# A change to a kernel

A Trainium2 kernel in raw Bass. Each change is traced through the code before it is run; then its result is given, and at the end why.

## The inputs

From the reference program:

~~~python
kernel_name = 'mk_vit_tower_d1_tok_img768_r4_a4e7ed'
~~~

The reference program's inputs, by name, type and shape:

~~~text
x: float32 [16, 3, 64, 64]
L0_tok_W0: float32 [64, 48]
L0_tok_b0: float32 [64]
L0_tok_W1: float32 [64, 192]
L0_tok_b1: float32 [64]
L0_tok_W2: float32 [64, 768]
L0_tok_b2: float32 [64]
L0_tok_Wf: float32 [192, 192]
L0_tok_bf: float32 [192]
L0_tok_idx0: int32 [4096]
L0_tok_idx1: int32 [1024]
L0_tok_idx2: int32 [256]
L0_attn_w_qkv: float32 [192, 576]
L0_attn_w_out: float32 [192, 192]
L0_attn_b_out: float32 [192]
L0_attn_ln_g: float32 [192]
L0_attn_ln_b: float32 [192]
L0_ffn_Wr: float32 [16, 192]
L0_ffn_W1: float32 [16, 192, 768]
L0_ffn_b1: float32 [16, 768]
L0_ffn_W2: float32 [16, 768, 192]
L0_ffn_b2: float32 [16, 192]
~~~

## The kernel

This version passes the check below. Parts that the changes do not touch are left out, as marked.

~~~python
import concourse.bass as bass
from concourse import mybir
from contextlib import ExitStack
def vit_tower(nc, x0, x1, x2, w0t, w1t, w2t, b012, wft, bf, idx0, idx1, idx2, w_qkv, w_out, b_out, ln_g, ln_b,
              wrt, ew1, eb1, ew2, eb2, c_ident, c_tri, c_interp1, c_interp2, c_iota, out):
    fp32, bf16, i32, u32 = mybir.dt.float32, mybir.dt.bfloat16, mybir.dt.int32, mybir.dt.uint32
    ALU, ACT, AX = mybir.AluOpType, mybir.ActivationFunctionType, mybir.AxisListType
    ds = bass.ds
    P = 128
    B, T, E = out.shape
    TT = T // P
    NT = B * TT
    GP = 16
    C0, C1, C2 = (a.shape[1] // B for a in (x0, x1, x2))
    T1, T2 = idx1.shape[0] // GP, idx2.shape[0] // GP
    EM = w0t.shape[1]
    KH = E // 2
    HD, HEADS = 16, E // 16
    U, HU = 4, HEADS // 4
    HH = HEADS // 2
    G, GU = HEADS // 4, 4
    TURN, READY = (1, 0, 3, 2), (2, 4, 4)
    NPART = 3
    QPART, KPART = (0, 1, 2, 0, 1, 0), (0, 0, 0, 1, 1, 2)
    KS = len(QPART) * HD
    KM = KS + NPART
    X0, X1, X2 = GP * C0, GP * C1, GP * C2
# ... lines 28 to 35 stand in the diff
    TOPK = 2
    PAIRS = TOPK * NT
    NTILE = PAIRS + NE - 1
    SEEN = 11
    NEARLY = 15
    assert TOPK * TT * SEEN - (NE - 1) >= NEARLY and NEARLY % 3 == 0
    NREST = NTILE - NEARLY
    LATE = NTILE - 3 * NE // 8
    AHEAD = 2
    NLANE, BY3, SHIFT = NREST // 4, 171, 9
    assert all(n * BY3 >> SHIFT == n // 3 for n in range(P))
    SEG = P + NT * P
    RW, PR = E + 16, 16
    OFF = 2 * NT * P + P + 2 * P * PR
# ... lines 50 to 57 stand in the diff
    assert NK * RT == E and NK == 3
    NW = 3
    NTOK, FIRST = NT * P, NT * P + P
    bias_d = nc.dram_tensor("expert_biases", (NE, P, FC + E), fp32).ap()
    pair_d = nc.dram_tensor("pair_rows", (2 * OFF, E), fp32).ap()
    ctx = ExitStack()
    with ctx:
        def sb(name, shape, dt=fp32):
            return ctx.enter_context(nc.sbuf_tensor(name, shape, dt))
        def ps(name, shape):
            return ctx.enter_context(nc.psum_tensor(name, shape, fp32))
        def sem(name):
            return ctx.enter_context(nc.semaphore(name))
        ident = sb("ident", [P, P])
        ident16 = sb("ident16", [P, P], bf16)
        tri = sb("tri", [P, P])
        tri16 = sb("tri16", [P, P], bf16)
        ones16 = sb("ones16", [P, P], bf16)
        ones = sb("ones", [P, P])
        mhalf = sb("mhalf", [P, TT])
        epsc = sb("epsc", [P, TT])
# ... lines 79 to 85 stand in the diff
        bf_b = sb("bf_b", [P, E])
        wT = sb("wT", [EM, X2 + X1 + X0])
        w1f = sb("w1f", [KH, NX1, E])
        w0f = sb("w0f", [P, E])
        hbias = sb("hbias", [P, E])
        HF = P // 2
        hl = [sb(f"hl{p}", [P, T]) for p in range(2)]
        LV1 = [slice(p * HF, p * HF + T1) for p in range(2)]
        LV0 = [slice((1 - p) * HF, (1 - p) * HF + X0) for p in range(2)]
        LV2 = [slice((1 - p) * HF + X0, (1 - p) * HF + X0 + T2) for p in range(2)]
        wqkv = sb("wqkv", [KH, 2, 3 * E])
        wo = sb("wo", [KH + 1, 2, E])
        wr = sb("wr", [KH, 2, NE])
        lng_b = sb("lng_b", [P, E])
        lnb_b = sb("lnb_b", [P, E])
        i0 = sb("i0", [P, TT, GP], i32)
        i1 = sb("i1", [P, T1 * GP // P], i32)
        i2 = sb("i2", [P, T2 * GP // P], i32)
        n_shared, n_pixels = 17800, 5840
        shared = sb("shared", [P, n_shared])
        pixels = sb("pixels", [P, n_pixels])
        def carve(memory, size):
            at = [0]
            def part(shape, dt=fp32):
                n = 1
                for d in shape[1:]:
                    n *= d
                if dt == bf16:
                    n //= 2
                a = memory[0:shape[0], at[0]:at[0] + n]
                at[0] += n
                assert at[0] <= size
                if dt != fp32:
                    a = a.bitcast(dt)
                names = "abcd"[:len(shape) - 1]
                if len(shape) == 2:
                    return a
                return a.rearrange(f"p ({' '.join(names)}) -> p {' '.join(names)}",
                                   **dict(zip(names[1:], shape[2:])))
            return part
        early_pixels = carve(pixels, n_pixels)
# ... lines 127 to 133 stand in the diff
        st1 = sb("st1", [P, TT, 6])
        mv1 = sb("mv1", [P, TT, 2])
        rs1 = sb("rs1", [P, TT])
        var1 = sb("var1", [P, TT])
        xn1 = sb("xn1", [P, TT, E])
        early = carve(shared, n_shared)
# ... lines 140 to 147 stand in the diff
        qs.append(early([KM, HEADS, T], bf16))
        ks.append(early([KM, HEADS, T], bf16))
        pT = early([P, HEADS, 2 * T])
        N_QK1 = NPART * QC * T // 2 + QC * T + HEADS * T
        N_X2 = B // B2 * (2 * X2 + E) + 2 * TOPK * TT + 2 * PR
        v = [sb(f"v{p}", [P, TT, HEADS, 2 * HD]) for p in range(2)]
        negmax = sb("negmax", [P, TT, HEADS])
        nmr = sb("nmr", [P, 2, TT, HH])
        nm = sb("nm", [P, 2, TT, NPART, HH], bf16)
        nmT = sb("nmT", [NPART * HH, 2, T], bf16)
        x1T_ = [sb("x1T", [KH, 2, T])]
        LIVE = 2 * T + TT * (2 * NE + 16 + TOPK) + TT * NE // 2 + TOPK * TT * (2 * NE + 1)
        over_x2 = carve(shared, N_QK1 + N_X2)
        over_x2([P, N_QK1 + N_X2 - LIVE])
        x1T_.append(over_x2([KH, 2, T]))
        lm = over_x2([P, TT, NE + 8])
        ls = over_x2([P, TT, NE + TOPK])
        ix = over_x2([P, TT, 8], u32)
        hot = over_x2([P, TOPK, TT, NE])
        cnt = over_x2([P, TT, NE], bf16)
        prod = over_x2([P, TOPK, TT, NE])
# ... lines 169 to 179 stand in the diff
        onT = sb("onT", [KH + 1, 2 * T])
        yb = sb("yb", [P, TT, E])
        st2 = sb("st2", [P, TT, 6])
        mv2 = sb("mv2", [P, TT, 2])
        rs2 = sb("rs2", [P, TT])
        var2 = sb("var2", [P, TT])
        yn = sb("yn", [P, TT, E])
        yg = sb("yg", [P, TT, E])
        yl = sb("yl", [P, TT, E])
        st3 = sb("st3", [P, TT, 6])
        mv3 = sb("mv3", [P, TT, 2])
        rs3 = sb("rs3", [P, TT])
        var3 = sb("var3", [P, TT])
        xr = [sb(f"xr{p}", [P, TT, TOPK, RW]) for p in range(2)]
        padt = sb("padt", [P, PR, RW])
        x2T = sb("x2T", [KH, 2 * T])
# ... lines 196 to 207 left out
        b1r = sb("b1r", [NE, FF])
        b1T = sb("b1T", [P, NE, FC])
# ... lines 210 to 220 left out
        late = carve(pixels, n_pixels)
# ... lines 222 to 250 left out
        under_q0 = carve(shared, N_QK1 + N_X2 - LIVE)
        w1h = [under_q0([P, NK, FF // 2]) for w in range(NW)]
        w2b = [under_q0([P, FC, E]) for w in range(NW)]
        bias = [under_q0([P, FC + E]) for w in range(NW)]
        CT, NC = 4, NT // 4
        over_q1 = carve(shared, n_shared)
# ... lines 257 to 261 left out
        pair = [part[0:NC], part[NC:2 * NC]]
        BK = ps("BK", [P, 8, 512])
        S, ST, M0, M1 = BK[:, 0:HU, :], BK[:, HU:2 * HU, :], BK[:, 6, :], BK[:, 7, :]
        def own_bank(n, which):
            return which == 1 and isinstance(n, int) and n == 0
        H = [[BK[:, b + c // HC, c % HC * P:(c % HC + 1) * P] for c in range(FC)] for b in (0, 6, 4)]
        LO, HI = slice(0, RT), slice(RT, P)
        XT = BK[:, 2:4, 0:P].rearrange("p h (s t) -> p h s t", s=2)
        Y = [BK[:, 4 + h, 0:E] for h in range(2)]
        def hidden(t):
            if t < NEARLY:
                return H[2 if t == 1 else 0]
            return H[(t - NEARLY + 1) % 2]
        names = ("ld_const ld_fold ld_idx0 ld_idx1 ld_idx2 ga0 ga1 ga2 dve_init pool_init act_xs "
                 "pe_xT pe_h pe_x1T pe_q pe_k pe_v pe_s pe_nmT pe_st pe_pv "
# ... lines 277 to 283 stand in the diff
                 "out_done dve_lane st_bias m_b0 m_b1 m_b2 r_hot").split()
        s = {n: sem(n) for n in names}
        N_QK = 16 * (NPART + len(KPART))
        n_fold, n_const = 16 * 9, 16 * 13
        block = ctx.enter_context(nc.Block())
        LAST, DEFER = B - 1, 3
        def over_images(eng, step, low, high, first, drain=None):
            def present(i):
                return lambda d: 0 <= i + d < B
            def everywhere(d):
                return True
            for i in range(-high, first):
                step(i, i % 2, present(i))
            with eng.Fori(1, B // 2 - 2) as k:
                step(2 * k + first - 2, first % 2, everywhere)
# ... lines 299 to 310 left out
        def moe_loads(sp):
# ... lines 312 to 314 left out
            def rows(t):
# ... lines 316 to 346 left out
            rows(0)
            rows(1)
# ... lines 349 to 351 left out
            rows(2)
# ... lines 353 to 356 left out
            rows(3)
# ... lines 358 to 379 left out
            for c in range(NC):
                for k, row in ((0, 0), (1, FIRST)):
                    sp.dma_start(pair[k][c], pair_d[row:row + NTOK, :].rearrange("(p t) e -> p t e", t=NT)
# ... lines 383 to 412 left out
        def t_up(pe, t):
# ... lines 414 to 419 left out
            for c in range(HC):
                for k in range(NK):
                    for h, rows in enumerate((LO, HI)):
                        last = nc.tensor.matmul(hidden(t)[h * HC + c], w1h[w][rows, (k + h) % NK, c * P:(c + 1) * P],
                                                xtT[p][rows, k, :], start=(c == 0 and k == 0), stop=(k == NK - 1),
                                                skip_group_check=True)
            last.then_inc(s["m_s1"], 1)
        def t_down(pe, t):
# ... lines 428 to 431 left out
            if t >= LATE:
                nc.tensor.matmul(Y[0], ident[:, :], bias[w][:, FC:FC + E], start=True, stop=False)
                for c in range(FC):
                    last = nc.tensor.matmul(Y[0], hT[p][:, c * P:(c + 1) * P], w2b[w][:, c, :],
                                            start=False, stop=(c == FC - 1))
                last.then_inc(s["m_s2"], 1)
                return
            for c in range(FC):
                for h, rows in enumerate((LO, HI)):
                    last = nc.tensor.matmul(Y[h], hT[p][rows, c * P:(c + 1) * P], w2b[w][rows, c, :],
                                            start=(c == 0), stop=(c == FC - 1))
# ... lines 443 to 454 left out
        def t_gelu(act, t):
# ... lines 456 to 460 left out
            for c in range(FC):
                last = nc.scalar.activation(hT[p][:, c * P:(c + 1) * P], hidden(t)[c], ACT.Gelu, bias=bias[w][:, c:c + 1])
            last.then_inc(s["m_gelu"], 1)
        def late_across(act, t):
# ... lines 465 to 468 left out
            nc.scalar.activation(xtT[p][:, 0:2, :].rearrange("p s (h t) -> p s h t", h=2),
                                 XT[:, :, :, :].rearrange("p h s t -> p s h t"), ACT.Copy)
            nc.scalar.activation(xtT[p][LO, 2, :].rearrange("p (h t) -> p h t", h=2), XT[HI, :, 1, :], ACT.Copy)
            nc.scalar.activation(xtT[p][HI, 2, :].rearrange("p (h t) -> p h t", h=2), XT[LO, :, 0, :], ACT.Copy) \
                .then_inc(s["m_xT"], 1)
        def late_copied(act, t):
# ... lines 475 to 477 left out
            nc.scalar.activation(ysum[r][:, :], Y[0], ACT.Copy).then_inc(s["m_y"], 1)
# ... lines 479 to 515 left out
        def running(dve, first, a, b):
# ... lines 517 to 521 left out
            assert sh == NE == 2 * PAD
# ... lines 523 to 604 left out
        def t_biased(dve, t):
# ... lines 606 to 609 left out
            then(dve, V.tensor_tensor(ysum[r][:, :], Y[0], bias[w][:, FC:FC + E], ALU.add))
            V.tensor_tensor(ysum[r][:, :], Y[1], ysum[r][:, :], ALU.add).then_inc(s["m_y"], 1)
        def moe_vector(dve):
# ... lines 613 to 628 left out
            dve.wait_ge(s["pool_r"], B)
            dve.wait_ge(s["r_hot"], 2)
            for c in range(NC):
                dve.wait_ge(s[f"ld_p{c}"], 32)
                at = range(c * CT, (c + 1) * CT)
                for t in at:
                    last = V.scalar_tensor_tensor(hr[:, t, :], pair[0][c][:, t - c * CT, :], r_gate[0][:, t:t + 1],
# ... lines 636 to 638 left out
                for t in at:
                    last = V.scalar_tensor_tensor(hr[:, t, :], pair[1][c][:, t - c * CT, :], r_gate[1][:, t:t + 1],
# ... lines 641 to 644 left out
            nc.gpsimd.indirect_dma_start(pair_d, bass.IndirectOffsetOnAxis(t_dst[:, t:t + 1], 0),
                                         ysum[t % NB][:, :], None).then_inc(s[f"m_sc{t % NB}"], 16)
        def t_fetch(pool, t):
            if t == NEARLY:
                pool.wait_ge(s["r_tab"], 1)
                for p in range(2):
                    pool.wait_ge(s[f"st_id{p}"], 16 * TOPK * TT * B // 2 + 16)
            pool.wait_ge(s["m_xT"], t - NB + 1)
            at = pool.value_load(rowi[0:1, t:t + 1], min_val=0, max_val=NE * SEG + P * PR - P)
            nc.gpsimd.dma_start(xt[t % NB][:, :], slot_d[ds(at, P), :]).then_inc(s[f"m_f{t % NB}"], 16)
        def moe_gpsimd(pool):
            for t in range(NEARLY - 5, NTILE):
                if t + 5 < NTILE:
                    t_fetch(pool, t + 5)
                t_place(pool, t)
# ... lines 660 to 666 stand in the diff
                (w2s[:, :, :], w2t.rearrange("(c p) e -> p c e", p=P)),
                (w1s[:, :, :], w1t.rearrange("(c p) e -> p c e", p=KH)),
                (w0s[:, :], w0t),
                (wf[:, :, :], wft.rearrange("(l e) n -> e l n", l=3)),
                *((bcol[:, l:l + 1], b012[l * EM:(l + 1) * EM, :]) for l in range(3)),
                (b1r[:, :], eb1),
            ]
            for dst, src in fold_inputs:
                sp.dma_start(dst, src).then_inc(s["ld_fold"], 16)
            before_rows = [
                (bf_b[:, :], bf.rearrange("a n -> (a n)").partition_broadcast(P)),
                *((hl[p][LV2[p], :], c_interp2) for p in range(2)), *((hl[p][LV1[p], :], c_interp1) for p in range(2)),
            ]
            behind_rows = [
                (wqkv[:, :, :], w_qkv.rearrange("(c p) n -> p c n", p=KH)),
                (tri[:, :], c_tri), (iota[:, :], c_iota),
                (wo[0:KH, :, :], w_out.rearrange("(c p) n -> p c n", p=KH)),
                (wo[KH:KH + 1, 1, :], b_out.rearrange("(a n) -> a n", a=1)),
                (wr[:, :, :], wrt.rearrange("(c p) n -> p c n", p=KH)),
# ... lines 686 to 711 left out
                    return
                at = 0
                for nq in range(NPART, 0, -1):
                    sp.dma_start(qs[p][at * HD:(at + nq) * HD, :, :],
                                 src[0:nq].rearrange("b (d h) t -> b d h t", d=HD)).then_inc(s[f"ld_qk{p}"], 16)
                    at += nq
            def step(i, p, on):
                q = 1 - p
                if on(1):
                    st_qk(i + 1, q, 0)
                    st_qk(i + 1, q, 1)
                    ld_qk(i + 1, q, 0)
                if on(0):
                    a_mx(i, p, 0)
                if on(1):
# ... lines 727 to 750 stand in the diff
            over_images(sp, step, 0, 1, 3)
            moe_loads(sp)
        @block.tensor
        def _(pe):
            pe.wait_ge(s["ld_fold"], n_fold)
            def transpose(dst, src, n):
# ... lines 757 to 810 stand in the diff
                pe.wait_ge(s["act_o1"], B // 4)
                pe.wait_ge(s["dve_wf"], 2)
                pe.wait_ge(s["ld_o2"], 32)
            def keep(n):
                for _ in range(n):
                    nc.tensor.matmul(ST[:, 0, 0:E], ident[:, :], lng_b[:, :], start=True, stop=True)
            def f_xT(n):
                for c in range(TT):
                    last = transpose(M0[0:X0, c * P:(c + 1) * P], xs0[:, c, :, :].rearrange("p g c -> p (g c)"), P)
                last.then_inc(s["pe_xT"], 1)
            def f_h(n, p):
                pe.wait_ge(s["act_xT"], n + 1)
                for c in range(TT):
                    last = nc.tensor.matmul(M0[:, c * E:(c + 1) * E], hl[p][:, c * P:(c + 1) * P],
                                            hrow[:, ds(n, 1), :].rearrange("p a e -> p (a e)"), start=True, stop=True)
                last.then_inc(s["pe_h"], 1)
            def f_x1T(n):
                pe.wait_ge(s["dve_x1"], n + 1)
                for c in range(2):
                    for t in range(TT):
                        last = transpose(M0[0:KH, (c * TT + t) * P:(c * TT + t + 1) * P],
                                         xn1[:, t, c * KH:(c + 1) * KH], P)
# ... lines 833 to 893 left out
            def b_onT(j, dst=M1):
                pe.wait_ge(s["dve_on"], TT * j + TT)
                for c in range(2):
                    for t in range(TT):
                        f = on[:, t, :, :].rearrange("p h d -> p (h d)")
                        last = transpose(dst[0:KH, (c * TT + t) * P:(c * TT + t + 1) * P],
                                         f[:, c * KH:(c + 1) * KH], P)
                last.then_inc(s["pe_onT"], 1)
            def b_y(j):
                pe.wait_ge(s["act_onT"], j + 1)
                for t in range(TT):
                    for c in range(2):
                        last = nc.tensor.matmul(M1[:, t * E:(t + 1) * E],
                                                onT[0:KH + c, (c * TT + t) * P:(c * TT + t + 1) * P], wo[0:KH + c, c, :],
                                                start=(c == 0), stop=(c == 1))
                last.then_inc(s["pe_yat"], 1)
            def b_x2T(j, dst=M1):
                pe.wait_ge(s["dve_x2"], j + 1)
                for c in range(2):
                    for t in range(TT):
                        last = transpose(dst[0:KH, (c * TT + t) * P:(c * TT + t + 1) * P],
                                         x2c[:, t, c * KH:(c + 1) * KH], P)
# ... lines 916 to 1039 left out
            def drain():
# ... lines 1041 to 1061 left out
                a_pv(j, p, 1, BK[:, HU + 1, :])
                a_pv(j, p, 2, BK[:, HU + 2, :])
# ... lines 1064 to 1112 left out
                t_down(pe, 9)
                t_up(pe, 11)
                t_rows(pe, 12)
                t_down(pe, 10)
                for t in range(12, NEARLY):
                    t_up(pe, t)
                    t_rows(pe, t + 1)
                    t_down(pe, t - 1)
            fold()
            level2()
            level1()
            pe.wait_ge(s["ld_const"], n_const)
            pe.wait_ge(s["dve_init"], 4)
            over_images(pe, step, -3, 3, 3, drain)
            moe_tensor(pe)
# ... lines 1128 to 1158 stand in the diff
                wait_prev(act, s["pe_h"], n - 1)
                nc.scalar.activation(hl[p][LV0[p], :], M0[0:X0, 0:T], ACT.Copy).then_inc(s["act_xT"], 1)
            def f_x1T(n, p):
                act.wait_ge(s["pe_x1T"], n + 1)
                wait_prev(act, s["pe_v"], n - 1)
                nc.scalar.activation(x1T_[p][:, :, :].rearrange("p c t -> p (c t)"), M0[0:KH, :], ACT.Copy) \
                    .then_inc(s["act_x1T"], 1)
            def f_qk(n, p, which, ready, done):
                act.wait_ge(ready, n + 1)
                wait_prev(act, s[f"st_q{'B' if which else 'A'}{1 - p}"], (16 if which else 48) * half(n + 1, 1 - p))
                part = qk[:, 0, STAGE[which], :]
                src = M1 if own_bank(n, which) else M0
                nc.scalar.activation(part, src[:, 0:part.shape[1] * T].rearrange("p (c t) -> p c t", t=T), ACT.Copy) \
                    .then_inc(done, 1)
            def f_qk2(n, which, ready, done):
                act.wait_ge(ready, n + 1)
                c = STAGE[which]
                nc.scalar.activation(qk[:, 1, c, :], qkr[:, c, :], ACT.Copy).then_inc(done, 1)
            def f_v(n, p):
                act.wait_ge(s["pe_v"], n + 1)
                wait_prev(act, s["pe_pv"], G * (n - 1))
                nc.scalar.activation(v[p][:, :, :, 0:HD],
                                     M0[:, 0:TT * E].rearrange("p (t h d) -> p t h d", t=TT, d=HD), ACT.Copy) \
                    .then_inc(s["act_v"], 1)
            def a_nmT(i, v):
                act.wait_ge(s["pe_nmT"], 2 * i + v + 1)
                wait_prev(act, s[f"ld_mx{v}"], 16 * i)
                nc.scalar.activation(nmT[:, v, :], M1[0:NPART * HH, 0:T], ACT.Copy).then_inc(s["act_nmT"], 1)
# ... lines 1187 to 1192 left out
            def a_oT(i, u, src=M1):
# ... lines 1194 to 1196 left out
                nc.scalar.activation(oT[:, u, :], src[:, 0:T], ACT.Copy).then_inc(s["act_oT"], 1)
            def b_onT(j, src=M1):
                act.wait_ge(s["pe_onT"], j + 1)
                wait_prev(act, s["pe_yat"], j)
                nc.scalar.activation(onT[0:KH, :], src[0:KH, :], ACT.Copy).then_inc(s["act_onT"], 1)
            def b_x2T(j, src=M1):
                act.wait_ge(s["pe_x2T"], j + 1)
                wait_prev(act, s["pe_lg"], j)
                nc.scalar.activation(x2T[:, :], src[0:KH, :], ACT.Copy).then_inc(s["act_x2T"], 1)
            def f_xs(n):
                wait_prev(act, s["pe_xT"], n)
                nc.scalar.activation(xs0[:, :, :, :].rearrange("p t g c -> p (t g) c"),
                                     g0[:, :, :, ds(n * C0, C0)].rearrange("p t g c -> p (t g) c"), ACT.Copy) \
                    .then_inc(s["act_xs"], 1)
            def f_h(n):
                act.wait_ge(s["pe_h"], n + 1)
                nc.scalar.activation(hr[:, ds(TT * n, TT), :], M0[:, 0:TT * E].rearrange("p (t e) -> p t e", e=E), ACT.Copy) \
                    .then_inc(s["act_h"], 1)
            def b_yb(j):
                act.wait_ge(s["pe_yat"], j + 1)
                wait_prev(act, s["dve_yn"], j)
                nc.scalar.activation(yb[:, :, :], M1[:, 0:TT * E].rearrange("p (t e) -> p t e", e=E), ACT.Copy) \
# ... lines 1219 to 1222 left out
            def b_xc(j, p):
                act.wait_ge(s[f"st_id{p}"], 16 * TOPK * TT * half(j, p) + 16)
                act.wait_ge(s["dve_x2"], j + 1)
                nc.scalar.activation(xr[p][:, :, :, 0:E], x2c[:, :, :].unsqueeze(2).to_broadcast([P, TT, TOPK, E]), ACT.Copy) \
# ... lines 1227 to 1271 left out
            def drain():
# ... lines 1273 to 1285 left out
                a_oT(j, 1, BK[:, HU + 1, :])
                a_oT(j, 2, BK[:, HU + 2, :])
# ... lines 1288 to 1311 left out
            act.wait_ge(s["ga0"], 16 * TT * GP)
# ... lines 1313 to 1315 left out
        def _(dve):
# ... lines 1317 to 1320 left out
            nc.vector.memset(onT[KH:KH + 1, :], 1.0)
# ... lines 1322 to 1325 left out
            for l in range(3):
                last = nc.vector.tensor_scalar(brep[:, l, :], ones[0:EM, :], bcol[:, l:l + 1], None, ALU.mult)
            last.then_inc(s["dve_b"], 1)
# ... lines 1329 to 1351 left out
            def lanes():
                made = [0]
                def then(ins):
                    made[0] += 1
                    ins.then_inc(s["dve_lane"], 1)
                    dve.wait_ge(s["dve_lane"], made[0])
                third, rest, at, tail, off = lane
                V = nc.vector
                dve.wait_ge(s["dve_init"], 5)
                then(V.tensor_scalar(lane_i[0][:, :], pid[:, :], float(BY3), None, ALU.mult))
                then(V.tensor_scalar(lane_i[1][:, :], lane_i[0][:, :], SHIFT, None, ALU.arith_shift_right))
                then(V.tensor_copy(third[:, :], lane_i[1][:, :]))
                then(V.scalar_tensor_tensor(rest[:, :], third[:, :], -3.0, pid[:, :], ALU.mult, ALU.add))
                then(V.scalar_tensor_tensor(at[:, :], rest[:, :], float(NLANE), third[:, :], ALU.mult, ALU.add))
# ... lines 1366 to 1389 stand in the diff
                for t in range(TT):
                    last = nc.vector.bn_stats(st[:, t, :], src(t))
                last.then_inc(done_st, 1)
                apart(dve)
                dve.wait_ge(done_st, n + 1)
                for t in range(TT):
                    last = nc.vector.bn_aggr(mv[:, t, :], st[:, t, :])
                last.then_inc(done_mv, 1)
            def normalize(dst, src, mv, rs):
                for t in range(TT):
                    last = nc.vector.tensor_scalar(dst(t), src(t), mv[:, t, 0:1], rs[:, t:t + 1],
                                                   ALU.subtract, ALU.mult)
                return last
            def f_hst(n):
# ... lines 1404 to 1413 left out
            def f_qk(n, which, ready, done):
# ... lines 1415 to 1418 left out
                nc.vector.scalar_tensor_tensor(qkr[:, c, :], src[:, 0:part.shape[1] * T].rearrange("p (c t) -> p c t", t=T),
# ... lines 1420 to 1441 left out
            def b_yn(j):
                dve.wait_ge(s["pool_rs2"], j + 1)
                wait_prev(dve, s["pool_h2"], j)
                normalize(lambda t: yn[:, t, :], lambda t: yb[:, t, :], mv2, rs2).then_inc(s["dve_yn"], 1)
            def b_stats(j):
                apart(dve)
                dve.wait_ge(s["pool_h2"], j + 1)
# ... lines 1449 to 1451 left out
            def b_x2(j):
                dve.wait_ge(s["pool_rs3"], j + 1)
                wait_prev(dve, s["pool_r"], j)
# ... lines 1455 to 1552 left out
            def ln_own(j):
                hj = hr[:, TT * j:TT * j + TT, :]
                dve.wait_ge(s["dve_yn"], j + 1)
                dve.wait_ge(s["pool_h2"], j)
# ... lines 1557 to 1640 left out
        def _(pool):
            nc.gpsimd.memset(mhalf[:, :], -0.5)
            nc.gpsimd.memset(epsc[:, :], EPS).then_inc(s["pool_init"], 1)
            nc.gpsimd.iota(pid_i[:, :], [[1, 1]], base=0, channel_multiplier=1).then_inc(s["pool_init"], 1)
            for p in range(2):
                for k in range(TOPK):
                    last = nc.gpsimd.iota(vid_i[:, p, k, :], [[1, TT]], base=k * FIRST + TT * (p - 2),
                                          channel_multiplier=NT)
            last.then_inc(s["pool_init"], 1)
            for p in range(2):
                last = nc.gpsimd.iota(pad_i[:, p, :], [[1, PR]], base=FIRST + NTOK + p * P * PR, channel_multiplier=PR)
            last.then_inc(s["pool_init"], 1)
            nc.gpsimd.iota(place_i[:, :], [[1, NEARLY // 3], [NEARLY // 3, 3]], base=0, channel_multiplier=0) \
                .then_inc(s["pool_init"], 1)
            nc.gpsimd.memset(cum[:, :, :, :], 1.0).then_inc(s["pool_init"], 1)
            pool.wait_ge(s["ld_idx2"], 16)
# ... lines 1657 to 1663 stand in the diff
            pool.wait_ge(s["ld_idx0"], 16)
# ... lines 1665 to 1683 stand in the diff
            pool.wait_ge(s["dve_init"], 5)
            nc.gpsimd.dma_start(slot_d[0:NE * SEG, :].rearrange("(e s) c -> e s c", e=NE)[:, 0:P, :]
                                .rearrange("e (b r) c -> e b (r c)", r=PR),
                                padt[:, :, :].rearrange("p r c -> p (r c)")).then_inc(s["st_id0"], 16)
            nc.gpsimd.dma_start(slot_d[NE * SEG:NE * SEG + P * PR, :].rearrange("(p r) c -> p (r c)", r=PR),
                                padt2[:, :, :].rearrange("p r c -> p (r c)")).then_inc(s["st_id1"], 16)
            def rsqrt(rs, mv, var, ready, free, added, done, n):
                pool.wait_ge(ready, n + 1)
                wait_prev(pool, free, n)
                nc.gpsimd.tensor_tensor(var[:, :], mv[:, :, 1], epsc[:, :], ALU.add).then_inc(added, 1)
                pool.wait_ge(added, n + 1)
                nc.gpsimd.tensor_tensor(rs[:, :], var[:, :], mhalf[:, :], ALU.pow).then_inc(done, 1)
            def f_qk3(n, which, ready, done):
                pool.wait_ge(ready, n + 1)
# ... lines 1698 to 1712 left out
            def ln(j):
                hj = hr[:, ds(TT * j, TT), :]
                pool.wait_ge(s["dve_yn"], j + 1)
                nc.gpsimd.tensor_tensor(yg[:, :, :], yn[:, :, :], lng_b[:, :].unsqueeze(1).to_broadcast([P, TT, E]),
                                        ALU.mult).then_inc(s["pool_ln"], 1)
                pool.wait_ge(s["pool_ln"], 2 * j + 1)
                nc.gpsimd.tensor_tensor(yl[:, :, :], yg[:, :, :], lnb_b[:, :].unsqueeze(1).to_broadcast([P, TT, E]),
                                        ALU.add).then_inc(s["pool_ln"], 1)
                pool.wait_ge(s["pool_ln"], 2 * j + 2)
                nc.gpsimd.tensor_tensor(hj, hj, yl[:, :, :], ALU.add).then_inc(s["pool_h2"], 1)
                apart(pool)
                pool.wait_ge(s["pool_h2"], j + 1)
            def res(j):
# ... lines 1726 to 1728 left out
                nc.gpsimd.tensor_tensor(hj, hj, x2c[:, :, :], ALU.add).then_inc(s["pool_r"], 1)
# ... lines 1730 to 1739 left out
            def step(i, p, on):
                if on(1):
                    f_qk3(i + 1, 0, s["act_q2"], s["pool_q3"])
                if on(-3):
                    rsqrt(rs3, mv3, var3, s["dve_mv3"], s["dve_x2"], s["pool_var3"], s["pool_rs3"], i - 3)
# ... lines 1745 to 1755 left out
                if on(-2):
                    rsqrt(rs2, mv2, var2, s["dve_mv2"], s["dve_yn"], s["pool_var2"], s["pool_rs2"], i - 2)
                if on(2):
                    rsqrt(rs1, mv1, var1, s["dve_mv1"], s["dve_x1"], s["pool_var1"], s["pool_rs1"], i + 2)
# ... lines 1760 to 1767 left out
            def rs2_(j):
                rsqrt(rs2, mv2, var2, s["dve_mv2"], s["dve_yn"], s["pool_var2"], s["pool_rs2"], j)
            def rs3_(j):
                rsqrt(rs3, mv3, var3, s["dve_mv3"], s["dve_x2"], s["pool_var3"], s["pool_rs3"], j)
# ... lines 1772 to 1834 left out
def kernel(**inputs):
# ... lines 1836 to 1841 left out
    B, C, H, _ = x.shape
    T, P = 256, 128
# ... lines 1844 to 1850 left out
    arrays = {
        "x0": patches(1), "x1": patches(2), "x2": patches(4),
# ... lines 1853 to 1855 left out
        "idx0": a[k + "idx0"], "idx1": a[k + "idx1"], "idx2": a[k + "idx2"],
# ... lines 1857 to 1860 left out
        "c_interp1": _interpolation(a[k + "idx1"].size // 16, T),
        "c_interp2": _interpolation(a[k + "idx2"].size // 16, T),
# ... lines 1863 to 1866 left out
    args = [nc.dram_tensor(n, v.shape, mybir.dt.from_np(v.dtype), kind="ExternalInput").ap()
            for n, v in arrays.items()]
    args.append(nc.dram_tensor("out", (B, T, 192), mybir.dt.float32, kind="ExternalOutput").ap())
# ... lines 1870 to 1872 left out
~~~

## The check

Each version is built for the chip and then run in the instruction-level simulator with its race detector on. The run must end, and the outputs must be finite and agree with the reference within bounds. A version can fail by a data race, a semaphore race, a deadlock, NaN or inf, wrong values, a read of memory that it has not written, or a refusal by the build. The simulator fills memory that was never written with NaN and refuses most reads of bytes that still belong to an earlier tile. The race detector takes semaphore waits and drains, with what follows from them, as order. Queue order serves between TensorE's matmuls and transposes, except in the row-tile case below; on another engine it does not order a compute instruction's write after an earlier compute instruction's read, whatever the distance. It also counts as data races, when nothing orders them, two engines on one PSUM bank and 32-partition quadrant, reads included; two matmuls from different row tiles of one tiling mode into one bank and quadrant; and two Pool instructions in which different Q7 cores both read or both write the same 16 partitions, the cores being counted from each operand's start partition. A wait on an engine's compute instruction covers its earlier compute instructions. Most reads of SBUF or PSUM bytes last written under another tensor's name are refused, padding included.

## Change 1, to the kernel above

~~~diff
--- before.py
+++ after.py
@@ -28,8 +28,9 @@
     QC = 2 * E // P
     STAGE = (slice(0, 2), slice(2, QC))
     RUNS = {0: ((0, 0, P), (1, 0, E - P), (1, E - P, P)), 1: ((2, 0, P),)}
-    NX1, NX2 = X1 // KH, X2 // P
+    NX1, NX2 = X1 // KH, X2 // KH
     G1, B2 = GP // NX1, P // T2
+    assert T2 * NX2 == P and T1 * NX1 == P and NX2 * (T2 * GP // P) == GP and G1 == T1 * GP // P
     assert X0 + T2 + T1 == P
     NE, _, FF = ew1.shape
     FC = FF // P
@@ -50,8 +51,6 @@
     EPS = 1e-5
     SCALE = 1.0 / HD ** 0.5
     slot_d = nc.dram_tensor("slot_rows", (NE * SEG + P * PR, RW), fp32).ap()
-    g1_d = nc.dram_tensor("level1_patches", (idx1.shape[0], x1.shape[1]), fp32).ap()
-    g2_d = nc.dram_tensor("level2_patches", (B, idx2.shape[0], C2), fp32).ap()
     o2_d = nc.dram_tensor("level2_rows", (B * T2, E), fp32).ap()
     qk_d = nc.dram_tensor("qk_parts", (2, 2, NPART, E, T), bf16).ap()
     RT, HC, NK = P // 2, FC // 2, 2 * E // P
@@ -79,7 +78,7 @@
         warm = sb("warm", [P, 1])
         w0s = sb("w0s", [X0, EM])
         w1s = sb("w1s", [KH, NX1, EM])
-        w2s = sb("w2s", [P, NX2, EM])
+        w2s = sb("w2s", [P, X2 // P, EM])
         wf = sb("wf", [EM, 3, E])
         bcol = sb("bcol", [EM, 3])
         brep = sb("brep", [EM, 3, P])
@@ -127,7 +126,6 @@
         g2 = early_pixels([P, T2 * GP // P, B * C2])
         g1r = early_pixels([P, T1 * GP // P, B * C1])
         g0 = early_pixels([P, TT, GP, B * C0])
-        g1 = carve(pixels, n_pixels)([T1, GP, B * C1])
         hrow = carve(pixels, n_pixels)([P, B, E])
         xs0 = sb("xs0", [P, TT, GP, C0])
         hr = sb("hr", [P, NT, E])
@@ -140,8 +138,8 @@
         qk = early([P, NPART, QC, T], bf16)
         qkr = early([P, QC, T])
         qs, ks = [early([KM, HEADS, T], bf16)], [early([KM, HEADS, T], bf16)]
-        x2r = early([P, B // B2, X2])
-        x2Ts = early([P, B // B2, NX2, P])
+        x2Ts = early([KH, B * T2, NX2])
+        early([P, 2 * B // B2 * X2 - B * T2 * NX2])
         o2s = early([P, B // B2, E])
         vid_i = early([P, 2, TOPK, TT], i32)
         pad_i = early([P, 2, PR], i32)
@@ -169,11 +167,11 @@
         rks = over_x2([P, TOPK, TT])
         under_qs = carve(shared, n_shared)
         under_qs([P, N_QK1 + N_X2])
-        g1t = under_qs([P, B // 2, X1])
-        under_qs([P, B // 2, X1])
+        g2t = under_qs([P, B, KH])
+        g1t = under_qs([P, B, KH])
         padt2 = under_qs([P, PR, RW])
         x1Ts = under_qs([KH, B // 2, NX1, P])
-        w2f = sb("w2f", [P, NX2, E])
+        w2f = sb("w2f", [KH, NX2, E])
         oT = sb("oT", [P, G, T])
         rden = sb("rden", [P, TT, HEADS])
         on = sb("on", [P, TT, HEADS, HD])
@@ -277,7 +275,7 @@
                  "pe_oT pe_onT pe_yat pe_x2T pe_lg act_xT act_x1T act_q act_k act_nmT act_exp "
                  "act_oT act_onT act_x2T dve_max pool_nmp pool_nm dve_on dve_rden act_h dve_st1 dve_mv1 dve_x1 dve_q dve_k pool_q3 pool_k3 act_q2 act_k2 act_v "
                  "act_yb dve_st2 dve_mv2 dve_yn dve_st3 dve_mv3 dve_x2 dve_lg dve_pick dve_ls dve_cnt dve_pr dve_adr act_ex pe_rk act_xc dve_ln pool_vid st_id0 st_id1 pool_rs1 pool_rs2 pool_rs3 "
-                 "pe_wT act_wT pe_wf act_wf dve_wf dve_g1 dve_b pe_x2T_ act_x2T_ pe_o2 dve_o2 st_o2 ld_x2 ld_o2 pe_x1T_ act_x1T_ pe_o1 act_o1 st_g2 st_g1 ld_g1 st_qA0 st_qA1 st_qB0 st_qB1 ld_qk0 ld_qk1 ld_mx0 ld_mx1 pool_var1 pool_var2 pool_var3 pool_ln pool_h2 pool_r "
+                 "pe_wT act_wT pe_wf act_wf dve_wf act_g2 dve_g1 dve_b pe_x2T_ act_x2T_ pe_o2 dve_o2 st_o2 ld_o2 pe_x1T_ act_x1T_ pe_o1 act_o1 st_qA0 st_qA1 st_qB0 st_qB1 ld_qk0 ld_qk1 ld_mx0 ld_mx1 pool_var1 pool_var2 pool_var3 pool_ln pool_h2 pool_r "
                  "r_dve r_diagd pe_row pe_tot r_tab r_early "
                  "m_x0 m_x1 m_x2 m_x3 m_wa0 m_wa1 m_wa2 m_wb0 m_wb1 m_wb2 m_f0 m_f1 m_f2 m_f3 m_tr m_xT m_s1 m_gelu m_s2 m_y "
                  "m_sc0 m_sc1 m_sc2 m_sc3 ld_p0 ld_p1 ld_p2 ld_p3 ld_p4 ld_p5 ld_p6 ld_p7 c_first c_out "
@@ -660,7 +658,9 @@
         @block.sync
         def _(sp):
             sp.dma_start(i2[:, :], idx2.rearrange("(p c) -> p c", p=P)).then_inc(s["ld_idx2"], 16)
-            sp.dma_start(i1[:, :], idx1.rearrange("(p c) -> p c", p=P)).then_inc(s["ld_idx1"], 16)
+            for c in range(NX1):
+                sp.dma_start(i1[c * T1:(c + 1) * T1, :], idx1.rearrange("(t h g) -> h t g", h=NX1, g=G1)[c]) \
+                    .then_inc(s["ld_idx1"], 16)
             sp.dma_start(i0[:, :, :], idx0.rearrange("(c p g) -> p c g", c=TT, g=GP)).then_inc(s["ld_idx0"], 16)
             fold_inputs = [
                 (ident[:, :], c_ident),
@@ -727,24 +727,11 @@
                     ld_qk(i + 1, q, 1)
                 if on(0):
                     a_mx(i, p, 1)
-            by_image = g2_d.rearrange("b (p c) n -> c p b n", p=P)
-            rows = g2_d.rearrange("(k b) (t g) n -> k (b t) (g n)", b=B2, g=GP)
-            sp.wait_ge(s["ga2"], 16 * (T2 * GP // P))
-            for c in range(T2 * GP // P):
-                sp.dma_start(by_image[c], g2[:, c, :].rearrange("p (b n) -> p b n", n=C2)).then_inc(s["st_g2"], 16)
             for dst, src in behind_rows:
                 sp.dma_start(dst, src).then_inc(s["ld_const"], 16)
-            sp.wait_ge(s["st_g2"], 16 * (T2 * GP // P))
-            for k in range(B // B2):
-                sp.dma_start(x2r[:, k, :], rows[k]).then_inc(s["ld_x2"], 16)
-            sp.wait_ge(s["ga1"], 16 * (T1 * GP // P))
-            sp.dma_start(g1_d.rearrange("(p c) n -> p c n", p=P), g1r[:, :, :]).then_inc(s["st_g1"], 16)
-            sp.wait_ge(s["st_g1"], 16)
-            sp.dma_start(g1[:, :, :], g1_d.rearrange("(t g) n -> t g n", g=GP)).then_inc(s["ld_g1"], 16)
             sp.wait_ge(s["dve_o2"], 1)
             sp.dma_start(o2_d.rearrange("(k q) e -> q k e", q=P), o2s[:, :, :]).then_inc(s["st_o2"], 16)
             sp.wait_ge(s["st_o2"], 16)
-            sp.wait_ge(s["dve_g1"], 1)
             for p in range(2):
                 sp.dma_start(hrow[LV2[p], p::2, :], o2_d.rearrange("(k a t) e -> a t k e", a=2, t=T2)[p]) \
                     .then_inc(s["ld_o2"], 16)
@@ -757,54 +744,54 @@
                 return nc.tensor.matmul(dst, src, ident[0:n, 0:n], start=True, stop=True, is_transpose=True)
             def fold():
                 flat = BK[:, 0:2, :].rearrange("p b n -> p (b n)")
-                for c in range(NX2):
+                for c in range(X2 // P):
                     transpose(flat[0:EM, c * P:(c + 1) * P], w2s[:, c, :], P)
                 for c in range(NX1):
                     transpose(flat[0:EM, X2 + c * KH:X2 + (c + 1) * KH], w1s[:, c, :], KH)
                 transpose(flat[0:EM, X2 + X1:X2 + X1 + X0], w0s[:, :], X0).then_inc(s["pe_wT"], 1)
                 pe.wait_ge(s["act_wT"], 1)
                 for c in range(NX2):
-                    nc.tensor.matmul(BK[:, 2 + c // 2, c % 2 * E:(c % 2 + 1) * E], wT[:, c * P:(c + 1) * P], wf[:, 2, :],
+                    nc.tensor.matmul(BK[0:KH, 2 + c // 2, c % 2 * E:(c % 2 + 1) * E], wT[:, c * KH:(c + 1) * KH], wf[:, 2, :],
                                      start=True, stop=True)
                 for c in range(NX1):
                     at = X2 + c * KH
-                    nc.tensor.matmul(BK[0:KH, 5, c * E:(c + 1) * E], wT[:, at:at + KH], wf[:, 1, :], start=True, stop=True)
+                    nc.tensor.matmul(BK[0:KH, 6, c * E:(c + 1) * E], wT[:, at:at + KH], wf[:, 1, :], start=True, stop=True)
                 for p in range(2):
-                    nc.tensor.matmul(BK[LV0[p], 6, 0:E], wT[:, X2 + X1:X2 + X1 + X0], wf[:, 0, :], start=True, stop=True)
+                    nc.tensor.matmul(BK[LV0[p], 7, 0:E], wT[:, X2 + X1:X2 + X1 + X0], wf[:, 0, :], start=True, stop=True)
                 pe.wait_ge(s["dve_b"], 1)
                 for l in range(3):
-                    last = nc.tensor.matmul(BK[:, 6, E:2 * E], brep[:, l, :], wf[:, l, :], start=(l == 0), stop=(l == 2))
+                    last = nc.tensor.matmul(BK[:, 7, E:2 * E], brep[:, l, :], wf[:, l, :], start=(l == 0), stop=(l == 2))
                 for c in range(FC):
-                    last = transpose(BK[:, 7, c * NE:(c + 1) * NE], b1r[:, c * P:(c + 1) * P], NE)
+                    last = transpose(BK[:, 7, 2 * E + c * NE:2 * E + (c + 1) * NE], b1r[:, c * P:(c + 1) * P], NE)
                 last.then_inc(s["pe_wf"], 1)
             def level2():
-                pe.wait_ge(s["ld_x2"], 16 * (B // B2))
-                pe.wait_ge(s["act_wf"], 1)
+                pe.wait_ge(s["act_g2"], 1)
+                for h in range(2):
+                    if h:
+                        pe.wait_ge(s["act_wf"], 1)
+                    for b in range(h * B2, (h + 1) * B2):
+                        last = transpose(BK[0:KH, b // 4, b % 4 * P:(b % 4 + 1) * P], g2t[:, b, :], P)
+                    last.then_inc(s["pe_x2T_"], 1)
+                pe.wait_ge(s["dve_g1"], 1)
+                for h in range(2):
+                    if h:
+                        pe.wait_ge(s["act_wf"], 2)
+                        pe.wait_ge(s["dve_wf"], 1)
+                    for b in range(h * B2, (h + 1) * B2):
+                        pair = BK[0:KH, 4 + b // 4, :].rearrange("p (k c a t) -> p k c a t", k=2, c=NX1, a=2)
+                        last = transpose(pair[:, b % 4 // 2, :, b % 2, :], g1t[:, b, :], P)
+                    last.then_inc(s["pe_x1T_"], 1)
                 for k in range(B // B2):
+                    pe.wait_ge(s["act_x2T_"], k + 1)
                     for c in range(NX2):
-                        at = k * NX2 + c
-                        last = transpose(BK[:, at // 4, at % 4 * P:(at % 4 + 1) * P], x2r[:, k, c * P:(c + 1) * P], P)
-                last.then_inc(s["pe_x2T_"], 1)
-                pe.wait_ge(s["dve_wf"], 1)
-                pe.wait_ge(s["dve_g1"], 1)
-                for b in range(B // 2):
-                    for c in range(NX1):
-                        at = b * NX1 + c
-                        last = transpose(BK[0:KH, 3 + at // 4, at % 4 * P:(at % 4 + 1) * P],
-                                         g1t[:, b, c * KH:(c + 1) * KH], P)
-                last.then_inc(s["pe_x1T_"], 1)
-                pe.wait_ge(s["act_x2T_"], 1)
-                for k in range(B // B2):
-                    for c in range(NX2):
-                        last = nc.tensor.matmul(BK[:, 7, k * E:(k + 1) * E], x2Ts[:, k, c, :], w2f[:, c, :],
+                        last = nc.tensor.matmul(BK[:, 0, k * E:(k + 1) * E], x2Ts[:, k * P:(k + 1) * P, c], w2f[:, c, :],
                                                 start=(c == 0), stop=(c == NX2 - 1))
                 last.then_inc(s["pe_o2"], 1)
             def level1():
-                pe.wait_ge(s["act_x1T_"], 1)
-                pe.wait_ge(s["dve_o2"], 1)
                 for b in range(B // 2):
+                    pe.wait_ge(s["act_x1T_"], b // 4 + 1)
                     for c in range(NX1):
-                        last = nc.tensor.matmul(BK[:, b // 2, b % 2 * E:(b % 2 + 1) * E], x1Ts[:, b, c, :],
+                        last = nc.tensor.matmul(BK[:, 2 + b // 2, b % 2 * E:(b % 2 + 1) * E], x1Ts[:, b, c, :],
                                                 w1f[:, c, :], start=(c == 0), stop=(c == NX1 - 1))
                     if b % 2:
                         last.then_inc(s["pe_o1"], 1)
@@ -1128,31 +1115,38 @@
         @block.scalar
         def _(act):
             def copies():
+                act.wait_ge(s["ga2"], 16 * (T2 * GP // P))
+                nc.scalar.activation(g2t[:, :, :].rearrange("p b (c n) -> p c b n", n=C2),
+                                     g2[:, :, :].rearrange("p c (b n) -> p c b n", n=C2), ACT.Copy).then_inc(s["act_g2"], 1)
                 act.wait_ge(s["pe_wT"], 1)
                 nc.scalar.activation(wT[:, :], BK[0:EM, 0:2, :].rearrange("p b n -> p (b n)")[:, 0:X2 + X1 + X0],
                                      ACT.Copy).then_inc(s["act_wT"], 1)
                 act.wait_ge(s["pe_wf"], 1)
                 nc.scalar.activation(w2f[:, :, :].rearrange("p (b c) e -> p b c e", c=2),
-                                     BK[:, 2:5, 0:2 * E].rearrange("p b (c e) -> p b c e", e=E), ACT.Copy)
-                nc.scalar.activation(w1f[:, :, :], BK[0:KH, 5, 0:2 * E].rearrange("p (c e) -> p c e", e=E), ACT.Copy) \
+                                     BK[0:KH, 2:6, 0:2 * E].rearrange("p b (c e) -> p b c e", e=E), ACT.Copy) \
                     .then_inc(s["act_wf"], 1)
-                nc.scalar.activation(b1T[:, :, :], BK[:, 7, 0:FC * NE].rearrange("p (c e) -> p e c", e=NE), ACT.Copy) \
+                nc.scalar.activation(w1f[:, :, :], BK[0:KH, 6, 0:2 * E].rearrange("p (c e) -> p c e", e=E), ACT.Copy)
+                nc.scalar.activation(b1T[:, :, :], BK[:, 7, 2 * E:2 * E + FC * NE].rearrange("p (c e) -> p e c", e=NE), ACT.Copy) \
                     .then_inc(s["act_wf"], 1)
-                act.wait_ge(s["pe_x2T_"], 1)
-                nc.scalar.activation(x2Ts[:, :, :, :].rearrange("p k c t -> p (k c t)"),
-                                     BK[:, 0:3, :].rearrange("p b n -> p (b n)"), ACT.Copy).then_inc(s["act_x2T_"], 1)
+                for h in range(2):
+                    act.wait_ge(s["pe_x2T_"], h + 1)
+                    nc.scalar.activation(x2Ts[:, h * P:(h + 1) * P, :].rearrange("p m g -> p (m g)"),
+                                         BK[0:KH, 2 * h:2 * h + 2, :].rearrange("p b n -> p (b n)"), ACT.Copy) \
+                        .then_inc(s["act_x2T_"], 1)
+                for h in range(2):
+                    act.wait_ge(s["pe_x1T_"], h + 1)
+                    nc.scalar.activation(x1Ts[:, h * 4:(h + 1) * 4, :, :].rearrange("p k c t -> p (k c t)"),
+                                         BK[0:KH, 4 + 2 * h:6 + 2 * h, :].rearrange("p b n -> p (b n)"), ACT.Copy) \
+                        .then_inc(s["act_x1T_"], 1)
                 act.wait_ge(s["act_wf"], 2)
                 nc.scalar.dma_start(bias_d[:, :, 0:FC].rearrange("e p c -> p e c"), b1T[:, :, :]).then_inc(s["st_bias"], 16)
                 nc.scalar.dma_start(bias_d[:, :, FC:FC + E], eb2.unsqueeze(1).to_broadcast([NE, P, E])) \
                     .then_inc(s["st_bias"], 16)
-                act.wait_ge(s["pe_x1T_"], 1)
-                nc.scalar.activation(x1Ts[:, :, :, :].rearrange("p b c t -> p (b c t)"),
-                                     BK[0:KH, 3:7, :].rearrange("p b n -> p (b n)"), ACT.Copy).then_inc(s["act_x1T_"], 1)
                 for b in range(B // 4):
                     act.wait_ge(s["pe_o1"], b + 1)
                     for p in range(2):
                         last = nc.scalar.activation(hrow[LV1[p], 4 * b + p:4 * b + p + 3:2, :],
-                                                    BK[LV1[p], b, 0:2 * E].rearrange("p (k e) -> p k e", e=E), ACT.Copy)
+                                                    BK[LV1[p], 2 + b, 0:2 * E].rearrange("p (k e) -> p k e", e=E), ACT.Copy)
                     last.then_inc(s["act_o1"], 1)
             def f_xT(n, p):
                 act.wait_ge(s["pe_xT"], n + 1)
@@ -1366,24 +1360,22 @@
                 V.tensor_scalar(tail[:, :], pid[:, :], float(3 * NLANE), None, ALU.is_ge)
                 then(V.tensor_tensor(off[:, :], pid[:, :], at[:, :], ALU.subtract))
                 then(V.scalar_tensor_tensor(place_of[:, :], off[:, :], tail[:, 0:1], at[:, :], ALU.mult, ALU.add))
+            dve.wait_ge(s["ga1"], 16 * G1)
+            nc.vector.tensor_copy(g1t[:, :, :].rearrange("p b (g c) -> p g b c", c=C1),
+                                  g1r[:, :, :].rearrange("p g (b c) -> p g b c", c=C1)).then_inc(s["dve_g1"], 1)
             lanes()
             dve.wait_ge(s["pe_wf"], 1)
-            nc.vector.tensor_tensor(hbias[:, :], BK[:, 6, E:2 * E], bf_b[:, :], ALU.add)
+            nc.vector.tensor_tensor(hbias[:, :], BK[:, 7, E:2 * E], bf_b[:, :], ALU.add)
             for p in range(2):
-                last = nc.vector.tensor_copy(w0f[LV0[p], :], BK[LV0[p], 6, 0:E])
+                last = nc.vector.tensor_copy(w0f[LV0[p], :], BK[LV0[p], 7, 0:E])
             last.then_inc(s["dve_wf"], 1)
-            dve.wait_ge(s["ld_g1"], 16)
-            for p in range(2):
-                last = nc.vector.tensor_copy(g1t[p * HF:p * HF + T1, :, :].rearrange("t k (g c) -> t k g c", c=C1),
-                                             g1[:, :, :].rearrange("t g (k a c) -> t k g a c", a=2, c=C1)[:, :, :, p, :])
-            last.then_inc(s["dve_g1"], 1)
             dve.wait_ge(s["dve_wf"], 1)
-            dve.wait_ge(s["dve_g1"], 1)
+            dve.wait_ge(s["pe_x1T_"], 2)
             for p in range(2):
                 last = nc.vector.tensor_copy(hrow[LV0[p], p::2, :], w0f[LV0[p], :].unsqueeze(1).to_broadcast([X0, B // 2, E]))
             last.then_inc(s["dve_wf"], 1)
             dve.wait_ge(s["pe_o2"], 1)
-            nc.vector.tensor_tensor(o2s[:, :, :], BK[:, 7, 0:2 * E].rearrange("p (k e) -> p k e", e=E),
+            nc.vector.tensor_tensor(o2s[:, :, :], BK[:, 0, 0:2 * E].rearrange("p (k e) -> p k e", e=E),
                                     hbias[:, :].unsqueeze(1).to_broadcast([P, B // B2, E]), ALU.add) \
                 .then_inc(s["dve_o2"], 1)
             def norm_stats(src, st, mv, done_st, done_mv, n):
@@ -1657,7 +1649,7 @@
             for c in range(T2 * GP // P):
                 nc.gpsimd.indirect_dma_start(g2[:, c, :], None, x2,
                                              bass.IndirectOffsetOnAxis(i2[:, c:c + 1], 0)).then_inc(s["ga2"], 16)
-            pool.wait_ge(s["ld_idx1"], 16)
+            pool.wait_ge(s["ld_idx1"], 32)
             for c in range(T1 * GP // P):
                 nc.gpsimd.indirect_dma_start(g1r[:, c, :], None, x1,
                                              bass.IndirectOffsetOnAxis(i1[:, c:c + 1], 0)).then_inc(s["ga1"], 16)
@@ -1665,19 +1657,6 @@
             for c in range(TT):
                 for g in range(GP):
                     at = c * GP + g
-                    if at == 9:
-                        pool.wait_ge(s["act_wf"], 2)
-                        pool.wait_ge(s["dve_wf"], 1)
-                    if at == 12:
-                        pool.wait_ge(s["act_x2T_"], 1)
-                    if at == 17:
-                        pool.wait_ge(s["dve_g1"], 1)
-                    if at == 20:
-                        pool.wait_ge(s["act_x1T_"], 1)
-                    if at == 24:
-                        pool.wait_ge(s["dve_o2"], 1)
-                    if at == 29:
-                        pool.wait_ge(s["ld_o2"], 32)
                     nc.gpsimd.indirect_dma_start(g0[:, c, g, :], None, x0,
                                                  bass.IndirectOffsetOnAxis(i0[:, c, g:g + 1], 0)) \
                         .then_inc(s["ga0"], 16)
~~~

### Trace

1. The diff in order.
 - Constants: `NX2` becomes X2 // KH; one assert is added.
 - DRAM `g1_d` and `g2_d` go.
 - `w2s` is sized by X2 // P.
 - SBUF `g1` goes from `pixels`.
 - `shared`: `x2r` goes, `x2Ts` is [KH, B*T2, NX2] plus a filler, `g2t` is new, `g1t` is [P, B, KH]; outside `shared`, `w2f` is [KH, NX2, E].
 - Semaphores: `act_g2` is added; `ld_x2`, `st_g2`, `st_g1`, `ld_g1` go.
 - SP: `i1` is loaded by two DMAs; the round trips through DRAM and the wait on `dve_g1` go.
 - PE: `fold` uses banks 0-1, 2-5, 6, 7; `level2` and `level1` are reordered.
 - ACT: `g2t` copy, new bank reads, `x2Ts` and `x1Ts` in halves, `hrow` from 2 + b.
 - DVE: `g1t` copy before `lanes()`, reads of bank 7 and bank 0, a wait on `pe_x1T_`.
 - Pool: `ld_idx1` is awaited at 32; six waits among the `g0` gathers go.

2. Sizes. E = 192, KH = 96, HEADS = 12, T = 256. `T1 * NX1 == P` with X1 = 192 gives NX1 = 2, T1 = 64, C1 = 12; with X0 = 48, T2 = 16, B2 = 8. X2 = 768 gives NX2 = 8, and B = 16 matches two 16-row sets of tokens in `x2Ts`. The new assert reads 16*8 = 128, 64*2 = 128, 8*2 = 16, 8 = 8. It holds.

3. Does `shared` still line up? `N_QK1` = 1152+768+3072 = 4992. The old x2 region was 1536+1536; the new one is 256*8 = 2048 plus the filler 3072-2048 = 1024. Both total 3072, so `o2s` and everything after keep their places. `under_qs` starts at 4992+3496 = 8488. `g2t` and `g1t` take 1536 each, as the old `g1t` and its gap did, so `padt2` stays at 11560. Space closes.

4. Whose bytes does the gap cover? `qs[1]` is 8488 to 10024 and `ks[1]` is 10024 to 11560. The old `g1t` lay in `qs[1]` only; the new one covers `ks[1]`, rows 96 to 98 included. Whether an initial memset fills rows KS:KM of `ks[1]` before this DVE copy stands in left-out lines. It stays an open doubt and carries no verdict.

5. Index loads. `i1[c * T1:(c + 1) * T1, :]` takes [64, 8] for c = 0 and 1, two DMAs of 16 each, and Pool waits 32, the full total. Partition c*64+t, column g then holds index (t, c, g). This closes.

6. `g2t`. ACT waits `ga2` at 32, then writes [P, b, (c n)], 2*48 = 96 wide. A transpose per image gives 96 rows by 128 columns, columns (t, group), and `x2Ts` takes them flat as m*8+g with m = image*16+t. The matmul slice `x2Ts[:, k * P:(k + 1) * P, c]` steps 8 elements over 128 columns, while `w2f[:, c, :]` holds weight rows c*96 onward. Partition p = t*8+g covers pixels 2g and 2g+1, thus rows g*96. The layout agrees.

7. PSUM in `level2`. Transposes for h = 0 go to banks 0-1, which `wT` has left, since PE waited `act_wT`. For h = 1 they go to banks 2-3 after `act_wf` at 1, which covers the ACT read of 2-5. The `g1t` transposes go to 4-5 for h = 0, after that same wait, and to 6-7 for h = 1 after `act_wf` at 2 and `dve_wf` at 1. The latter covers both DVE reads of bank 7. `pe_o2` reuses bank 0 after `act_x2T_` at 1; `level1` uses 2-5 after `act_x2T_` at 2 and `act_x1T_` at 1 or 2. Bank 4 is read by the first `x1Ts` half before b = 4, and bank 5 before b = 6. These reuses by PE close.

8. Are the reads between `pe_wf` and those reuses apart by bank? `fold` now writes `BK[LV0[p], 7, 0:E]`, `BK[:, 7, E:2 * E]` and the b1 transposes at `BK[:, 7, 2 * E + c * NE:...]`. All three products share bank 7. Before, the first two were in bank 6 and the third in bank 7. One `pe_wf` increment releases all readers.

9. The ACT reader: `act.wait_ge(s["pe_wf"], 1)`, the `w2f` copy from banks 2-5, the `w1f` copy from bank 6, then `b1T` from `BK[:, 7, 2 * E:2 * E + FC * NE]`, which increments `act_wf` to 2. There is no wait on any DVE semaphore between `pe_wf` and this read.

10. The DVE reader: `lanes()`, whose waits are `dve_init` and `dve_lane`, then `dve.wait_ge(s["pe_wf"], 1)`, then `tensor_tensor(hbias, BK[:, 7, E:2 * E], ...)` and two `tensor_copy` from `BK[LV0[p], 7, 0:E]`, then `dve_wf` 1. There is no wait on `act_wf`. Could `lanes()` put DVE later? Its own lane semaphore says nothing about ACT. Could another chain order them? ACT's wait on `pe_wf` descends from `dve_b`, an increment before these DVE reads. PE's wait on `act_wf` 2 and `dve_wf` 1 joins both only afterwards. So nothing orders them.

11. Overlap of place: `b1T` and `hbias` both cover all 128 partitions of bank 7, hence all four quadrants; only columns differ. The Trainium skill's PSUM page says that ScalarE reading beside VectorE reading on one bank and quadrant collides even with disjoint columns, and that readers can get wrong data. The check counts such a pair as a data race, reads included. The suspicion stands.

12. Remaining places. `hrow` overlays `g2` and `g1r` in `pixels` (0 to 3072), while `g0` sits at 3072 to 4608. DVE writes `hrow` after `pe_x1T_` 2, which follows `act_g2` and `dve_g1` through PE, so both pixel copies are done. SP's `hrow` load follows `dve_o2`, later on DVE. ACT's `hrow` writes follow `pe_o1`. The removed Pool waits guarded no `g0` bytes against `hrow`. The removed SP wait on `dve_g1` is implied by `dve_o2`, a later DVE instruction.

13. Weighing. The bank 7 pair follows directly from printed lines and is unordered on every schedule; it comes right after `fold`, ahead of the attention phase. The possible overwrite of `ks[1]` constants would show only in values and rests on left-out lines. The forecast is a data race: the ACT read for `b1T` against the DVE reads for `hbias` and `w0f` in PSUM bank 7.

Verdict before the run: it fails with a data race (chance of passing: 5 in 100).

### Result

The version failed with a data race.

~~~text
PsumBankConflict: PSUM bank conflict (core 0): DVE READ(BK) and the earlier Activation READ(BK) both use PSUM bank 7, partitions 0-31, and nothing orders them: the earlier instruction is Activation instruction #5 and engine DVE is only synchronized with Activation instructions through #2.
Prior Instruction I-9359 : ACT Activation out=[dt.float32@b1T_set:[[96, 128], [1, 96]]] in=[dt.float32@BK_set+3968:[[4096, 128], [1, 16], [16, 6]], 0, 1, 0] func=ActivationFunctionType.Copy  update:S[act_wf]++1
Current Instruction I-11205 : DVE TensorTensor wait:S[pe_wf]>=1 out=[dt.float32@hbias_set:[[192, 128], [1, 192]]] in=[dt.float32@BK_set+3776:[[4096, 128], [1, 192]], dt.float32@bf_b_set:[[192, 128], [1, 192]]] op=AluOpType.add 
~~~

## Trying a fix

Steps 8 to 11 found it. `BK_set+3968` is bank 7 at column 384, the earlier ACT read for `b1T`; `BK_set+3776` is column 192, the DVE read for `hbias`. DVE must wait for `act_wf` at 2, which also puts its `w0f` reads behind ACT.

~~~diff
--- before.py
+++ after.py
@@ -1366,4 +1366,5 @@
             lanes()
             dve.wait_ge(s["pe_wf"], 1)
+            dve.wait_ge(s["act_wf"], 2)
             nc.vector.tensor_tensor(hbias[:, :], BK[:, 7, E:2 * E], bf_b[:, :], ALU.add)
             for p in range(2):
~~~

ACT raises `act_wf` to 2 with the `b1T` copy itself, so every DVE read of bank 7 follows it. No cycle arises: ACT gets there on `ga2`, `pe_wT` and `pe_wf`, and the DVE increment `dve_b` that PE needs comes earlier. The count 2 is the full total. The remaining risk is the doubt of step 4, `g1t` over rows of `ks[1]` that left-out lines may fill beforehand. It could show now. Chance of passing: 66 in 100.

The patched version produced NaN or inf.

~~~text
NonfiniteError: shared has 2 nan elements, 0.015782828282828284%
~~~

### A second try, on top of the first

The first fault is gone, and one that it hid shows: the doubt of step 4. The message counts 2 NaN as 0.015782828% of an operand in `shared`, so 12672 elements, which is 99 * 128: KM rows by P tokens, the shape of a `ks` operand. `g1t` at 10024 to 11560 is exactly `ks[1]` on all 128 partitions. Rows KS:KM, 96 to 98, likely hold constants set once by left-out lines; the DVE copy puts fp32 pixels over them, and some halves read as bf16 are NaN. The line `g1t = under_qs([P, B, KH])` replaced a gap that spared them. The repair must keep these rows free. `x1Ts` has only KH = 96 partitions, so it can lie there, with `padt2` and `g1t` behind it in `pT`.

~~~diff
--- before.py
+++ after.py
@@ -169,7 +169,7 @@
         under_qs([P, N_QK1 + N_X2])
         g2t = under_qs([P, B, KH])
+        x1Ts = under_qs([KH, B // 2, NX1, P])
+        padt2 = under_qs([P, PR, RW])
         g1t = under_qs([P, B, KH])
-        padt2 = under_qs([P, PR, RW])
-        x1Ts = under_qs([KH, B // 2, NX1, P])
         w2f = sb("w2f", [KH, NX2, E])
         oT = sb("oT", [P, G, T])
~~~

`x1Ts` takes 10024 to 12072 on rows 0 to 95, `padt2` 12072 to 15400, `g1t` 15400 to 16936, the same end as before and under 17800. Rows 96 to 98 of `ks[1]` stay untouched; `padt2` and `g1t` lie in `pT`, which begins at 11560 and is filled only in the attention phase. PE reads both tiles before its attention work. The risks are a left-out order that relied on the old place of `padt2`, and a further hidden fault. Chance of passing: 82 in 100.

The patched version passed the check.

The wait on `act_wf` cures the race: DVE's reads of bank 7 follow ACT's. It gives up their overlap with the `w2f` and `w1f` copies. The run bears out that the old placement of tiles gave the NaN. That left-out lines set constants in rows 96 to 98 was a guess, likely but not shown, and the order around `padt2` was guessed too. The try's line that PE reads both tiles holds for `g1t` and `x1Ts`, not for `padt2`: a DMA issued from Pool reads `padt2`, and the order of that read before the writes of `pT` stands in left-out lines. `x1Ts` does not fit in `ks[1]`: 512 of its 2048 words reach into `pT`. The patched version was not run on a chip.

## Why change 1 failed

The deciding rule, stated by the check and the Trainium skill's PSUM page, goes by bank and 32-partition quadrant, reads included: two engines there need an order even on different columns. Before the change the b1 products were in bank 7 and those that DVE reads in bank 6, so the two readers were apart.

The second fault has its own rule: a tile may borrow bytes only while they hold nothing that is needed later. Before the change a gap left all of `ks[1]` alone.

On a chip, that page says simultaneous ScalarE and VectorE reads of one bank and quadrant raise an error and mostly return wrong data, so harm is possible. Whether these two would meet in time was not run.

The trace in hindsight. The forecast of a data race was right, decided by steps 8 to 11. The sizes 4992, 3496, 8488, 10024 and 11560 recount correctly. Step 2 misstates one size: `x2Ts` holds B*T2 = 256 tokens, which are two sets of 128 (8 images of 16 tokens each), not two 16-row sets; nothing later rests on it. Step 1 miscounts the removed Pool waits: seven waits go, at six places among the gathers, since the place `at == 9` holds two. The verdict does not rest on that either.

Step 4 was right to keep its doubt open. With the race gone the run gave NaN, and with `g1t` moved off `ks[1]` it passed, so the overlap was very likely a real second fault; the lines that would fill those rows remain left out. Step 13 says that it "would show only in values"; it showed as NaN, which the check counts apart from wrong values. The patched version puts `x1Ts` at 10024, on partitions 0 to 95 only, and `g1t` at 15400 to 16936.

To carry over. When PSUM products are repacked into fewer banks, list every engine that reads or writes each bank after the shared increment, and require an order, by a direct wait or through a chain of waits, between two engines on one bank and quadrant even if both only read different columns. When a gap in a shared memory is filled, find out first whose bytes it spared, partition by partition.
